# Wider attention matmuls: one score matmul per unit, and transposed-score units regrouped by key tile with matching exp and causal-select views

A Trainium2 kernel in raw Bass, reviewed for correctness before it was run.

## The reference

~~~python
import numpy as np
import jax
import jax.numpy as jnp
def _softmax(x, axis=-1):
    return jax.nn.softmax(x, axis=axis)
def _gelu(x):
    return jax.nn.gelu(x, approximate=True)
def _silu(x):
    return jax.nn.silu(x)
def _sigmoid(x):
    return jax.nn.sigmoid(x)
def _layernorm(x, axis=-1, eps=1e-05):
    m = jnp.mean(x, axis=axis, keepdims=True)
    v = jnp.var(x, axis=axis, keepdims=True)
    return (x - m) / jnp.sqrt(v + eps)
def _scatter_add(tgt, idx, src, axis=0):
    return tgt.at[idx].add(src)
def _segment_sum(src, seg, n):
    return jax.ops.segment_sum(src, seg, n)
kernel_name = 'mk_seq_preln_d2_jaxref_r8_522aa0'
def setup_inputs(seed: int=0):
    np.random.seed(seed)
    _w = jnp.asarray
    def _L0_attn_setup():
        import jax, jax.numpy as jnp
        import numpy as np
        import math
        B, N, D, H = (1, 512, 128, 16)
        HS = D // H
        NEG_INF = -10000.0
        key = jax.random.key(seed)
        k1, k2, k3, k4, k5 = jax.random.split(key, 5)
        return {'encodings': jax.random.normal(k1, (B, N, D), dtype=jnp.float32), 'attn_W': jax.random.normal(k2, (D, 3 * D), dtype=jnp.float32) * 0.02, 'attn_b': jax.random.normal(k3, (3 * D,), dtype=jnp.float32) * 0.02, 'out_W': jax.random.normal(k4, (D, D), dtype=jnp.float32) * 0.02, 'out_b': jax.random.normal(k5, (D,), dtype=jnp.float32) * 0.02}
    _L0_attn_in = _L0_attn_setup()
    def _L0_ffn_setup():
        import jax, jax.numpy as jnp
        import numpy as np
        B, T, D, H, E = (4, 256, 128, 256, 8)
        TOP_K = int(E * 0.25)
        key = jax.random.key(seed)
        ks = jax.random.split(key, 6)
        x = jax.random.normal(ks[0], (B, T, D), dtype=jnp.float32)
        gate = jax.random.normal(ks[1], (D, E), dtype=jnp.float32)
        W1 = jax.random.normal(ks[2], (E, D, H), dtype=jnp.float32) * D ** (-0.5)
        b1 = jnp.zeros((E, H), dtype=jnp.float32)
        W2 = jax.random.normal(ks[3], (E, H, D), dtype=jnp.float32) * H ** (-0.5)
        b2 = jnp.zeros((E, D), dtype=jnp.float32)
        return {'x': x, 'gate': gate, 'W1': W1, 'b1': b1, 'W2': W2, 'b2': b2}
    _L0_ffn_in = _L0_ffn_setup()
    def _L1_attn_setup():
        import jax, jax.numpy as jnp
        import numpy as np
        B, S, D, H = (2, 256, 128, 16)
        HD = D // H
        key = jax.random.key(seed)
        k0, k1, k2 = jax.random.split(key, 3)
        return {'x': jax.random.normal(k0, (B, S, D), jnp.float32), 'qkv_w': jax.random.normal(k1, (D, 3 * D), jnp.float32) / np.sqrt(D).astype(np.float32), 'qkv_b': jnp.zeros((3 * D,), jnp.float32), 'out_w': jax.random.normal(k2, (D, D), jnp.float32) / np.sqrt(D).astype(np.float32), 'out_b': jnp.zeros((D,), jnp.float32)}
    _L1_attn_in = _L1_attn_setup()
    def _L1_ffn_setup():
        import jax, jax.numpy as jnp
        import numpy as np
        NUM_EXPERTS = 8
        TOP_K = 2
        key = jax.random.key(seed)
        ks = jax.random.split(key, 5)
        B, L, E, H, N = (2, 256, 128, 256, NUM_EXPERTS)
        return {'x': jax.random.normal(ks[0], (B, L, E), dtype=jnp.float32), 'gate_kernel': jax.random.normal(ks[1], (E, N), dtype=jnp.float32) / np.sqrt(E), 'w0_kernel': jax.random.normal(ks[2], (N, E, H), dtype=jnp.float32) / np.sqrt(E), 'w1_kernel': jax.random.normal(ks[3], (N, E, H), dtype=jnp.float32) / np.sqrt(E), 'wo_kernel': jax.random.normal(ks[4], (N, H, E), dtype=jnp.float32) / np.sqrt(H)}
    _L1_ffn_in = _L1_ffn_setup()
    _d = {'L0_attn_encodings': _L0_attn_in['encodings'], 'L0_attn_attn_W': _L0_attn_in['attn_W'], 'L0_attn_attn_b': _L0_attn_in['attn_b'], 'L0_attn_out_W': _L0_attn_in['out_W'], 'L0_attn_out_b': _L0_attn_in['out_b'], 'L0_ffn_gate': _L0_ffn_in['gate'], 'L0_ffn_W1': _L0_ffn_in['W1'], 'L0_ffn_b1': _L0_ffn_in['b1'], 'L0_ffn_W2': _L0_ffn_in['W2'], 'L0_ffn_b2': _L0_ffn_in['b2'], 'L1_attn_qkv_w': _L1_attn_in['qkv_w'], 'L1_attn_qkv_b': _L1_attn_in['qkv_b'], 'L1_attn_out_w': _L1_attn_in['out_w'], 'L1_attn_out_b': _L1_attn_in['out_b'], 'L1_ffn_gate_kernel': _L1_ffn_in['gate_kernel'], 'L1_ffn_w0_kernel': _L1_ffn_in['w0_kernel'], 'L1_ffn_w1_kernel': _L1_ffn_in['w1_kernel'], 'L1_ffn_wo_kernel': _L1_ffn_in['wo_kernel']}
    _x0 = _d['L0_attn_encodings']
    _d['L0_attn_encodings'] = jax.random.normal(jax.random.fold_in(jax.random.key(seed), 1), (32, 256, 128), dtype=_x0.dtype)
    del _x0
    return _d
def reference(L0_attn_encodings, L0_attn_attn_W, L0_attn_attn_b, L0_attn_out_W, L0_attn_out_b, L0_ffn_gate, L0_ffn_W1, L0_ffn_b1, L0_ffn_W2, L0_ffn_b2, L1_attn_qkv_w, L1_attn_qkv_b, L1_attn_out_w, L1_attn_out_b, L1_ffn_gate_kernel, L1_ffn_w0_kernel, L1_ffn_w1_kernel, L1_ffn_wo_kernel):
    def _L0_attn_ref(encodings, attn_W, attn_b, out_W, out_b):
        import jax, jax.numpy as jnp
        import numpy as np
        import math
        B, N, D, H = (1, 512, 128, 16)
        HS = D // H
        NEG_INF = -10000.0
        b, n, d = encodings.shape
        qkv = encodings @ attn_W + attn_b
        qkv = qkv.reshape(b, n, H, 3 * HS).transpose(0, 2, 1, 3)
        q, k, v = jnp.split(qkv, 3, axis=-1)
        scores = jnp.einsum('bhki,bhqi->bhkq', k, q) / math.sqrt(HS)
        mask = jnp.arange(n)[:, None] <= jnp.arange(n)[None, :]
        scores = jnp.where(mask, scores, jnp.float32(NEG_INF))
        prob = jax.nn.softmax(scores, axis=2)
        combined = jnp.einsum('bhkq,bhkl->bhql', prob, v)
        out = combined.transpose(0, 2, 1, 3).reshape(b, n, d)
        return out @ out_W + out_b
    def _L0_ffn_ref(x, gate, W1, b1, W2, b2):
        import jax, jax.numpy as jnp
        import numpy as np
        B, T, D, H, E = (4, 256, 128, 256, 8)
        TOP_K = int(E * 0.25)
        raw_gate = jax.nn.softmax(jnp.einsum('btd,de->bte', x, gate), axis=-1)
        topk_scores, topk_idx = jax.lax.top_k(raw_gate, TOP_K)
        mask = jax.nn.one_hot(topk_idx, E, dtype=raw_gate.dtype).sum(axis=-2)
        gate_topk = mask * raw_gate
        gate_topk = gate_topk / jnp.maximum(gate_topk.sum(axis=-1, keepdims=True), 1e-12)
        h = jax.nn.relu(jnp.einsum('btd,edh->beth', x, W1) + b1[None, :, None, :])
        expert_out = jnp.einsum('beth,ehd->betd', h, W2) + b2[None, :, None, :]
        out = jnp.einsum('bte,betd->btd', gate_topk, expert_out)
        return out
    def _L1_attn_ref(x, qkv_w, qkv_b, out_w, out_b):
        import jax, jax.numpy as jnp
        import numpy as np
        B, S, D, H = (2, 256, 128, 16)
        HD = D // H
        b, s, d = x.shape
        h, hd = (H, d // H)
        scale = 1.0 / np.sqrt(hd).astype(np.float32)
        qkv = (x @ qkv_w + qkv_b).reshape(b, s, 3, h, hd)
        q, k, v = (qkv[:, :, 0], qkv[:, :, 1], qkv[:, :, 2])
        logits = jnp.einsum('bqhd,bkhd->bhqk', q, k)
        causal_mask = jnp.triu(jnp.ones((s, s), bool), 1)
        logits = jnp.where(causal_mask, -jnp.inf, logits) * scale
        att = jax.nn.softmax(logits, axis=-1)
        out = jnp.einsum('bhqk,bkhd->bqhd', att, v).reshape(b, s, d)
        return out @ out_w + out_b
    def _L1_ffn_ref(x, gate_kernel, w0_kernel, w1_kernel, wo_kernel):
        import jax, jax.numpy as jnp
        import numpy as np
        NUM_EXPERTS = 8
        TOP_K = 2
        B, L, E = x.shape
        gate_logits = jnp.einsum('ble,en->bln', x, gate_kernel)
        top_k_weights, top_k_indices = jax.lax.top_k(gate_logits, TOP_K)
        softmax_probs = jax.nn.softmax(top_k_weights.astype(jnp.float32), axis=-1)
        weights = jnp.zeros_like(gate_logits)
        b_idx = jnp.arange(B)[:, None, None]
        l_idx = jnp.arange(L)[:, None]
        weights = weights.at[b_idx, l_idx, top_k_indices].set(softmax_probs)
        layer_w0 = jnp.einsum('ble,neh->blnh', x, w0_kernel)
        layer_w1 = jnp.einsum('ble,neh->blnh', x, w1_kernel)
        layer_mult = jax.nn.silu(layer_w0) * layer_w1
        intermediate = jnp.einsum('blnh,nhe->blne', layer_mult, wo_kernel)
        output = jnp.einsum('blne,bln->ble', intermediate, weights)
        return output
    x = L0_attn_encodings
    x = x + _L0_attn_ref(_layernorm(x, axis=-1), L0_attn_attn_W, L0_attn_attn_b, L0_attn_out_W, L0_attn_out_b)
    x = x + _L0_ffn_ref(_layernorm(x, axis=-1), L0_ffn_gate, L0_ffn_W1, L0_ffn_b1, L0_ffn_W2, L0_ffn_b2)
    x = x + _L1_attn_ref(_layernorm(x, axis=-1), L1_attn_qkv_w, L1_attn_qkv_b, L1_attn_out_w, L1_attn_out_b)
    x = x + _L1_ffn_ref(_layernorm(x, axis=-1), L1_ffn_gate_kernel, L1_ffn_w0_kernel, L1_ffn_w1_kernel, L1_ffn_wo_kernel)
    return x
_drawn_inputs = setup_inputs
def setup_inputs(seed=0):
    import zlib
    import numpy as np
    out = dict(_drawn_inputs(seed))
    spreads = {'L0_ffn_b1': (0.0, 0.1),
     'L0_ffn_b2': (0.0, 0.1),
     'L1_attn_qkv_b': (0.0, 0.1),
     'L1_attn_out_b': (0.0, 0.1)}
    factors = {'L0_attn_attn_b': 2.913}
    for name, (base, spread) in spreads.items():
        noise = np.random.default_rng([zlib.crc32(name.encode()), seed]).standard_normal(out[name].shape)
        drawn = base * np.exp(spread * noise) if base else spread * noise
        out[name] = jnp.asarray(drawn.astype(out[name].dtype))
    for name, factor in factors.items():
        out[name] = (out[name] * factor).astype(out[name].dtype)
    return out
~~~

## The kernel before

This version passed the check below.

Parts that the change does not touch are left out, as marked.

~~~python
from contextlib import ExitStack
import concourse.bass as bass
from concourse import mybir
ALU = mybir.AluOpType
ACT = mybir.ActivationFunctionType
AX = mybir.AxisListType
F32 = mybir.dt.float32
F32R = mybir.dt.float32r
BF16 = mybir.dt.bfloat16
P = 128
D = 128
SEQ = 256
TILES = SEQ // P
HEADS = 16
HD = D // HEADS
GROUPS = 4
SLOTS = HEADS // GROUPS
EXPERTS = 8
HID = 256
CHUNKS = HID // P
EPS = 1e-5
SCALE = float(HD) ** -0.5
FILL = -10000.0
FLOOR = -FILL / SCALE
NEG = -1e30
RING = 3
VG, VC = 137, 32
VW = GROUPS * VG
UNITS = 3 * GROUPS
class Batch:
    def __init__(self, least, loop, count):
# ... lines 32 to 34 left out
        self.number = self.least if loop is None else loop * RING + least
        self.ring = self.least % RING
        self.turn = self.least // RING if loop is None else loop + least // RING
def pipeline(eng, count, deepest, step):
# ... lines 39 to 48 left out
def build(nc, w, x_dram, out_dram):
    BATCHES = x_dram.shape[0]
    with ExitStack() as ctx:
        def sb(name, shape, dt=F32):
            return ctx.enter_context(nc.sbuf_tensor(name, shape, dt))
        def sem(name):
            return ctx.enter_context(nc.semaphore(name))
        X = sb("X", [P, BATCHES * TILES, D])
        kz = sb("kz", [P, RING, HEADS, SEQ], F32R)
        q_stack = sb("q_stack", [P, RING, GROUPS, SEQ], F32R)
        k_stack = sb("k_stack", [P, RING, GROUPS, SEQ], F32R)
        probs = sb("probs", [P, GROUPS, SLOTS, 3 * P])
        v_pad = sb("v_pad", [P, RING, TILES, VW])
        qk_hi = sb("qk_hi", [P, 2, SEQ], F32R)
# ... lines 63 to 76 left out
        c_fill = sb("c_fill", [P, RING, TILES, HEADS])
        c_u = sb("c_u", [P, RING, TILES * SLOTS, GROUPS, HD + 1])
        o_rows = sb("o_rows", [P, 2, SEQ])
        o_sum = sb("o_sum", [P, TILES * SLOTS, GROUPS, HD + 1])
        o_rden = sb("o_rden", [P, TILES * SLOTS * GROUPS])
        o_norm = sb("o_norm", [P, TILES, D])
        o_t = sb("o_t", [P, SEQ])
        ident = sb("ident", [P, P])
        ident_b = sb("ident_b", [P, P], BF16)
        mask_b = sb("mask_b", [P, SLOTS, P], BF16)
        later = sb("later", [P, 2, P])
        sel = sb("sel", [P, 4, GROUPS, P], F32R)
        sel_f = probs[:, 0, :, :].rearrange("p a b -> p (a b)")[:, 0:GROUPS * P].rearrange("p (g o) -> p g o", g=GROUPS)
        one_rows = sb("one_rows", [P, HEADS])
        w_raw = sb("w_raw", [P, 2, 3, D])
# ... lines 92 to 109 left out
        g_rows = sb("g_rows", [P, SEQ])
        raw_up = probs[:, 0:2, :, :].rearrange("p a b c -> p (a b c)")[:, 0:EXPERTS * HID]
        hid = probs[:, 2, :, :].rearrange("p a b -> p (a b)")[:, 0:2 * CHUNKS * SEQ].rearrange("p (a c t) -> p a c t", a=2, c=CHUNKS)
        silu = probs[:, 3, :, :].rearrange("p a b -> p (a b)")[:, 0:2 * CHUNKS * SEQ].rearrange("p (a c t) -> p a c t", a=2, c=CHUNKS)
        kz_flat = kz[:, :, :, :].rearrange("p a b c -> p (a b c)")
        NUP = EXPERTS * HID
        up_w = [kz_flat[:, i * NUP:(i + 1) * NUP] for i in range(4)]
        ps = ctx.enter_context(nc.psum_tensor("ps", [P, 8, 512], F32))
        BS, BT, BO, BA, BB, BR = (0, 1), (2, 3), 4, 5, 6, 7
        U0, U1, BY, BTR, BG = (0, 1), (2, 3), (4, 5), 6, 7
        names = """ln_mv rstd_ok xn_ok t_ps xt_hi_ok xt_lo_ok qk_ps qk_hi_ok qk_lo_ok e_ps ks_ok qs_ok
            v_ps v_ok s_ps s_max m_ok mt_ps m_rep st_ps p_exp p_sel pv_ok o_rows_ok ot_ps o_norm_ok
            t2_ps o_t_ok y_ps x_ok u_ps c_ok cu_ok os_ok b_ok st_ok ag_ok nm_ok mh_ok rd_ok""".split()
        S = {n: sem("a_" + n) for n in names}
        fnames = """ln_mv rstd_ok xn_ok t_ps xt_hi_ok xt_lo_ok lg_ps t_ok e_ok g_ok gt_ps gr_ok y9_ps y9_ok
            up_ps silu_ok hid_ok y_ps x_ok st_ok ag_ok top""".split()
        F = {n: sem("f_" + n) for n in fnames}
# ... lines 127 to 145 left out
        def one_tile(b, t):
            return X[:, b.number * TILES + t, :]
        def v_view(r, kt, n):
            return v_pad[:, r, kt, :].rearrange("p (g x) -> p g x", g=GROUPS)[:, :, 0:SLOTS * VC]\
                .rearrange("p g (c y) -> p g c y", c=SLOTS)[:, :, :, 0:n]
        TURNS = [(BATCHES - r + RING - 1) // RING for r in range(RING)]
        TOP = 15
        FIRST = 4
# ... lines 154 to 156 left out
        def _(sp):
# ... lines 158 to 171 left out
            for layer in range(2):
                base = layer * BATCHES
                def step(at):
                    b = at(0)
                    if b.exists:
# ... lines 177 to 180 left out
                        for part in range(3):
                            for c in range(SLOTS):
                                row = 32 * part + HD * c
                                dst = kz[row:row + HD, b.ring, :, :].rearrange("p (g c) t -> p g c t", c=SLOTS)[:, :, c, :]
                                sp.dma_start(dst.bitcast(F32), k_stack[row:row + HD, b.ring, :, :].bitcast(F32))\
                                  .then_inc(kz_in[b.ring], 16)
                pipeline(sp, BATCHES, 4, step)
                sp.wait_ge(S["x_ok"], BATCHES * (layer + 1))
                sp.dma_start(w_down[:, :, :, :], w["down"][layer].rearrange("e (c p) d -> p e c d", p=P)).then_inc(w_ffn_in, 16)
                for i, up in enumerate(w["up"][layer]):
                    if i:
                        sp.wait_ge(up_split, 4)
# ... lines 193 to 200 left out
        def _(pool):
# ... lines 202 to 210 left out
            nc.gpsimd.tensor_copy(ident_b[:, :], ident[:, :]).then_inc(masks_ok, 1)
            for kind, parts in enumerate(((0, 1), (2,), (0, 2), (1,))):
                if kind:
                    pool.wait_ge(sel_ok, kind)
                link(nc.gpsimd.memset(sel_f, 0.0))
                for part in parts:
                    for g in range(GROUPS):
                        view = sel_f[:, g, 32 * part:32 * part + 32]
                        ins = nc.gpsimd.affine_select(out=view, in_=view, compare_op=ALU.not_equal, fill=1.0,
                                                      base=-32 * g, pattern=[[-1, 32]], channel_multiplier=1)
                ins.then_inc(sel_f_ok, 1)
            link(nc.gpsimd.memset(mask_b[:, :, :], 0.0))
            nc.gpsimd.affine_select(out=mask_b[:, :, :], in_=mask_b[:, :, :], compare_op=ALU.is_ge, fill=NEG,
                                    base=0, pattern=[[0, SLOTS], [-1, P]], channel_multiplier=1).then_inc(masks_ok, 1)
            link(nc.gpsimd.memset(later[:, :, :], 1.0))
            nc.gpsimd.affine_select(out=later[:, 0, :], in_=later[:, 0, :], compare_op=ALU.is_gt, fill=0.0,
                                    base=0, pattern=[[-1, P]], channel_multiplier=1).then_inc(masks_ok, 1)
            link(nc.gpsimd.memset(floor1[:, :], FLOOR))
            nc.gpsimd.affine_select(out=floor1[:, :], in_=floor1[:, :], compare_op=ALU.not_equal, fill=3e38,
                                    base=-(P - 1), pattern=[[0, 1]], channel_multiplier=1).then_inc(masks_ok, 1)
            link(nc.gpsimd.memset(one_rows[:, :], 1.0))
            link(nc.gpsimd.affine_select(out=one_rows[:, :], in_=one_rows[:, :], compare_op=ALU.is_ge, fill=0.0,
                                         base=-96, pattern=[[-2, HEADS]], channel_multiplier=1))
            nc.gpsimd.affine_select(out=one_rows[:, :], in_=one_rows[:, :], compare_op=ALU.is_ge, fill=0.0,
                                    base=97, pattern=[[2, HEADS]], channel_multiplier=-1).then_inc(masks_ok, 1)
            for layer in range(2):
                base = layer * BATCHES
                if layer:
                    pool.wait_ge(F["x_ok"], BATCHES * EXPERTS)
                for r in range(RING):
                    ins = nc.gpsimd.memset(kz[:, r, :, :].bitcast(F32), 0.0)
                ins.then_inc(kz_zero, 1)
                def rstd_of(b, M):
                    after(pool, M["ln_mv"], b, 1, 1, base)
                    nc.gpsimd.tensor_tensor(rstd[:, :], var_eps[:, :], minus_half[:, :], ALU.pow).then_inc(M["rstd_ok"], 1)
                def select_unit(b, g, kind):
                    after(pool, S["p_exp"], b, UNITS, 3 * g + kind + 1, base)
                    pool.sem_inc(pool_passed)
                    view = probs[:, g, :, kind * P:(kind + 1) * P]
                    nc.gpsimd.affine_select(out=view, in_=view, compare_op=ALU.is_ge, fill=0.0, base=0,
                                            pattern=[[0, SLOTS], [1, P]], channel_multiplier=-1).then_inc(S["p_sel"], 1)
                def step(at):
                    b0, b2, b3 = at(0), at(2), at(3)
                    if b0.exists:
                        rstd_of(b0, S)
                    for slot in range(12):
                        if slot == 2 and b0.exists:
                            after(pool, S["xn_ok"], b0, 1, 1, base)
                            nc.gpsimd.tensor_tensor(tiles(b0), tiles(b0), b_out[:, layer, :].unsqueeze(1).broadcast_to([P, TILES, D]),
                                                    ALU.add).then_inc(S["b_ok"], 1)
                        b, u = (b2, slot - 9) if slot >= 9 else (b3, slot + 3)
                        if b.exists and u % 3 != 1:
                            select_unit(b, u // 3, u % 3)
                pipeline(pool, BATCHES, 4, step)
                def fstep(at):
                    b0 = at(0)
                    if b0.exists:
                        rstd_of(b0, F)
                        after(pool, F["t_ok"], b0, 1, 1, base)
                        nc.gpsimd.tensor_tensor(gt["e"][:, :, :], base_e[:, :, :], gt["t"][:, :, :], ALU.pow).then_inc(F["e_ok"], 1)
                pipeline(pool, BATCHES, 2, fstep)
        @block.scalar
        def _(act):
            def norm_t_hi(b, M, base):
                after(act, M["t_ps"], b, 1, 1, base)
                nc.scalar.activation(xt_hi[:, b.ring, :], ps[:, BB if M is S else BTR, 0:SEQ], ACT.Copy).then_inc(M["xt_hi_ok"], 1)
            for layer in range(2):
                base = layer * BATCHES
                act.wait_ge(masks_ok, 5)
                act.wait_ge(w_attn[layer], 64)
                act.wait_ge(consts_dve, 1)
                act.wait_ge(kz_zero, layer + 1)
                for r in range(RING):
                    ins = nc.scalar.activation(kz[96:P, r, :, :], one_rows[96:P, :].unsqueeze(2).broadcast_to([32, HEADS, SEQ]), ACT.Copy)
                ins.then_inc(kz_ok, 1)
                def step(at):
                    b0, b2, b3, b4 = at(0), at(2), at(3), at(4)
                    for slot in range(12):
                        if slot == 0 and b4.exists:
                            after(act, S["pv_ok"], b4, GROUPS, GROUPS, base)
                            after(act, S["ot_ps"], at(5), 1, 1, base)
                            nc.scalar.activation(o_rows[:, :, :].rearrange("p a t -> p (a t)"), ps[:, BO, :], ACT.Copy)\
# ... lines 293 to 306 left out
                                ins = nc.scalar.activation(qk_hi[:, t, :], ps[:, BA, t * SEQ:(t + 1) * SEQ], ACT.Identity, bias=b_qk[:, layer, t:t + 1])
                            ins.then_inc(S["qk_hi_ok"], 1)
                        if slot in (6, 8, 9, 10) and b0.exists:
                            e = (6, 8, 9, 10).index(slot)
                            after(act, S["e_ps"], b0, 4, e + 1, base)
                            dst = (k_stack if e < 2 else q_stack)[:, b0.ring, 2 * (e % 2):2 * (e % 2) + 2, :]
                            if e == 0:
                                p = at(RING)
                                if p.exists:
                                    act.wait_ge(kz_in[p.ring], (p.turn + (layer * TURNS[p.ring] + 1)) * 192)
                            if e == 2:
                                after(act, S["st_ps"], at(RING), UNITS, UNITS, base)
                            nc.scalar.activation(dst, ps[:, BA if e % 2 == 0 else BB, :].rearrange("p (g t) -> p g t", g=2), ACT.Copy)\
                              .then_inc(S["ks_ok" if e < 2 else "qs_ok"], 1)
                        if slot == 7 and b2.exists:
                            after(act, S["mt_ps"], b2, 1, 1, base)
                            after(act, S["s_ps"], b2, UNITS, UNITS, base)
                            nc.scalar.activation(q_stack[96:P, b2.ring, :, :], ps[96:P, BB, 0:SEQ].unsqueeze(1).broadcast_to([32, GROUPS, SEQ]), ACT.Copy)\
                              .then_inc(S["m_rep"], 1)
                            if layer == 0:
                                after(act, S["cu_ok"], at(2 + RING), 1, 1, base)
                                nc.scalar.activation(c_fill[:, b2.ring, :, :], neg_m[:, b2.ring, :, :], ACT.Exp, bias=fill_bias[:, :], scale=SCALE)\
                                  .then_inc(S["c_ok"], 1)
                        b, u = (b2, slot - 9) if slot >= 9 else (b3, slot + 3)
                        if b.exists:
                            g, kind = u // 3, u % 3
                            after(act, S["st_ps"], b, UNITS, u + 1, base)
                            p = at(3) if slot >= 9 else at(4)
                            if kind == 0:
                                after(act, S["pv_ok"], p, GROUPS, g + 1, base)
                            nc.scalar.activation(probs[:, g, :, kind * P:(kind + 1) * P], ps[:, BT[u % 2], :].rearrange("p (c q) -> p c q", c=SLOTS), ACT.Exp, scale=SCALE)\
                              .then_inc(S["p_exp"], 1)
                pipeline(act, BATCHES, 4, step)
                def fstep(at):
                    b0, b1 = at(0), at(1)
                    for slot in range(8):
                        if slot == 2 and b0.exists:
                            norm_t_hi(b0, F, base)
                        if slot == 7 and b0.exists and layer == 0:
                            after(act, F["gt_ps"], b0, 1, 1, base)
                            nc.scalar.activation(g_rows[:, :], ps[:, BG, 0:SEQ], ACT.Copy).then_inc(F["gr_ok"], 1)
                        if b1.exists:
                            e = slot
                            after(act, F["up_ps"], b1, EXPERTS, e + 1, base)
                            if layer == 0:
                                if e >= 2:
                                    after(act, F["y_ps"], b1, EXPERTS, e - 1, base)
                                else:
                                    after(act, F["y_ps"], at(2), EXPERTS, EXPERTS - 1 + e, base)
                                for ch in range(CHUNKS):
                                    ins = nc.scalar.activation(hid[:, e % 2, ch, :], ps[:, U0[e % 2], ch * SEQ:(ch + 1) * SEQ], ACT.Relu, bias=b_up[:, e, ch:ch + 1])
                                ins.then_inc(F["hid_ok"], 1)
                            else:
                                if e >= 2:
                                    after(act, F["hid_ok"], b1, EXPERTS, e - 1, base)
                                else:
                                    after(act, F["hid_ok"], at(2), EXPERTS, EXPERTS - 1 + e, base)
                                nc.scalar.activation(silu[:, e % 2, :, :].rearrange("p c t -> p (c t)"), ps[:, U0[e % 2], :], ACT.Silu).then_inc(F["silu_ok"], 1)
                act.wait_ge(w_gate_in, 64)
                act.wait_ge(up_split, 2 if layer == 0 else 6)
                pipeline(act, BATCHES, 2, fstep)
        @block.tensor
        def _(pe):
            pe.wait_ge(masks_ok, 5)
            pe.wait_ge(sel_ok, 4)
            for layer in range(2):
                base = layer * BATCHES
                pe.wait_ge(w_attn[layer], 64)
                pe.wait_ge(consts_dve, 1)
                def turn_norm(b, M, bank):
                    after(pe, M["xn_ok"], b, 1, 1, base)
                    for t in range(TILES):
                        ins = nc.tensor.transpose(ps[:, bank, t * P:(t + 1) * P], xn[:, t, :], ident[:, :])
                    ins.then_inc(M["t_ps"], 1)
                def step(at):
                    b0, b1, b2, b3, b4 = (at(i) for i in range(5))
                    for slot in range(12):
                        b, u = (b1, slot - 6) if slot >= 6 else (b2, slot + 6)
                        if b.exists:
                            g, kind = u // 3, u % 3
                            qt, kt = (0, 1, 1)[kind], (0, 0, 1)[kind]
                            if u == 0:
                                if b.least == 0:
                                    pe.wait_ge(kz_ok, layer + 1)
                                pe.wait_ge(kz_in[b.ring], (b.turn + (layer * TURNS[b.ring] + 1)) * 192)
                                after(pe, S["qs_ok"], b, 2, 2, base)
                            if u >= 2:
                                after(pe, S["s_max"], b, UNITS, u - 1, base)
                            else:
                                after(pe, S["s_max"], at(2), UNITS, UNITS - 1 + u, base)
                            bank = ps[:, BS[u % 2], :]
                            if kind != 1:
                                nc.tensor.matmul(bank, ident_b[:, :], mask_b[:, :, :].rearrange("p c k -> p (c k)"), start=True, stop=False, skip_group_check=True)
                            for c in range(SLOTS):
                                ins = nc.tensor.matmul(bank[:, c * P:(c + 1) * P], q_stack[:, b.ring, g, qt * P:(qt + 1) * P],
                                                       kz[:, b.ring, g * SLOTS + c, kt * P:(kt + 1) * P], start=(kind == 1), stop=True, skip_group_check=True)
                            ins.then_inc(S["s_ps"], 1)
                        if slot == 7 and b2.exists:
                            after(pe, S["m_ok"], b2, 1, 1, base)
                            after(pe, S["xt_lo_ok"], b0, 1, 1, base)
                            for t in range(TILES):
                                ins = nc.tensor.transpose(ps[:, BB, t * P:(t + 1) * P], m_pad[:, t, :].bitcast(F32), ident[:, :])
                            ins.then_inc(S["mt_ps"], 1)
                        b, u = (b2, slot - 9) if slot >= 9 else (b3, slot + 3)
                        if b.exists:
                            g, kind = u // 3, u % 3
                            qt, kt = (0, 1, 1)[kind], (0, 0, 1)[kind]
                            if u == 0:
                                after(pe, S["m_rep"], b, 1, 1, base)
                            if u >= 2:
                                after(pe, S["p_exp"], b, UNITS, u - 1, base)
                            else:
                                after(pe, S["p_exp"], at(3), UNITS, UNITS - 1 + u, base)
                            for c in range(SLOTS):
                                ins = nc.tensor.matmul(ps[:, BT[u % 2], c * P:(c + 1) * P], kz[:, b.ring, g * SLOTS + c, kt * P:(kt + 1) * P],
                                                       q_stack[:, b.ring, g, qt * P:(qt + 1) * P], start=True, stop=True, skip_group_check=True)
                            ins.then_inc(S["st_ps"], 1)
                        if slot in (2, 5, 8, 11) and b3.exists:
                            g = (slot - 2) // 3
                            after(pe, S["p_sel"], b3, 2 * GROUPS, 2 * g + 2, base)
                            if g == 0:
                                after(pe, S["v_ok"], b3, 1, 1, base)
                                after(pe, S["o_rows_ok"], b4, 1, 1, base)
                            col = 0 if g < 3 else SEQ
                            for kt in range(TILES):
                                for c in range(SLOTS):
                                    lo = g * P + c * VC if g < 3 else 3 * VG + c * VC
                                    ins = nc.tensor.matmul(ps[32 * c:32 * c + 32, BO, col + kt * P:col + SEQ], v_pad[:, b3.ring, kt, lo:lo + 32],
                                                           probs[:, g, c, 0:SEQ] if kt == 0 else probs[:, g, c, SEQ:3 * P],
                                                           start=(kt == 0 and g in (0, 3)), stop=(kt == 1), skip_group_check=True)
                            ins.then_inc(S["pv_ok"], 1)
                        if slot == 1 and b4.exists:
                            after(pe, S["o_rows_ok"], b4, 1, 1, base)
                            after(pe, S["x_ok"], at(5), 1, 1, base)
                            for half in range(2):
                                for t in range(TILES):
                                    ins = nc.tensor.transpose(ps[:, BR, (2 * half + t) * P:(2 * half + t + 1) * P], o_rows[:, half, t * P:(t + 1) * P], ident[:, :])
                            ins.then_inc(S["ot_ps"], 1)
                        if slot == 3 and b4.exists:
                            after(pe, S["o_norm_ok"], b4, 1, 1, base)
                            for t in range(TILES):
                                ins = nc.tensor.transpose(ps[:, BR, t * P:(t + 1) * P], o_norm[:, t, :], ident[:, :])
                            ins.then_inc(S["t2_ps"], 1)
                        if slot == 5 and b4.exists:
                            after(pe, S["o_t_ok"], b4, 1, 1, base)
                            for t in range(TILES):
                                ins = nc.tensor.matmul(ps[:, BR, SEQ + t * P:SEQ + (t + 1) * P], o_t[:, t * P:(t + 1) * P], w_out[:, layer, :], start=True, stop=True, skip_group_check=True)
                            ins.then_inc(S["y_ps"], 1)
                        if slot == 1 and b1.exists:
                            after(pe, S["qs_ok"], b1, 2, 2, base)
                            after(pe, S["xt_lo_ok"], b1, 1, 1, base)
                            for t in range(TILES):
                                for j, (a, ww) in enumerate(((xt_hi, w_hi), (xt_lo, w_hi), (xt_hi, w_lo))):
                                    ins = nc.tensor.matmul(ps[:, BB, t * P:(t + 1) * P], a[:, b1.ring, t * P:(t + 1) * P], ww[:, layer, 2, :], start=(j == 0), stop=(j == 2), skip_group_check=True)
                            ins.then_inc(S["v_ps"], 1)
                        if slot == 2 and b0.exists:
                            after(pe, S["v_ok"], b1, 1, 1, base)
                            turn_norm(b0, S, BB)
                        if slot == 4 and b0.exists:
# ... lines 466 to 471 left out
                            for t in range(2):
                                for j, (a, ww) in enumerate(((xt_hi, w_hi), (xt_lo, w_hi), (xt_hi, w_lo))):
                                    ins = nc.tensor.matmul(ps[:, BA, t * SEQ:(t + 1) * SEQ], ww[:, layer, t, :], a[:, b0.ring, :], start=(j == 0), stop=(j == 2), skip_group_check=True)
                            ins.then_inc(S["qk_ps"], 1)
                        if slot in (6, 8, 9, 10) and b0.exists:
# ... lines 477 to 486 left out
                            for g2 in range(2):
                                g = 2 * (e % 2) + g2
                                for part, src in enumerate((qk_hi, qk_lo)):
                                    ins = nc.tensor.matmul(ps[:, BA if e % 2 == 0 else BB, g2 * SEQ:(g2 + 1) * SEQ], sel[:, 2 * (e >= 2) + part, g, :], src[:, t, :],
                                                           start=(part == 0), stop=(part == 1), skip_group_check=True)
                            ins.then_inc(S["e_ps"], 1)
                        if slot == 11 and b2.exists and layer == 0:
                            after(pe, S["v_ok"], b2, 1, 1, base)
                            after(pe, S["qs_ok"], b0, 2, 1, base)
                            for t, kt, m, first in ((0, 0, 0, True), (0, 1, 1, False), (1, 1, 0, True)):
                                vv = v_view(b2.ring, kt, HD + 1)
                                ins = nc.tensor.matmul(ps[:, BA, t * 144:(t + 1) * 144], later[:, m, :], vv, start=first, stop=(kt == 1), skip_group_check=True)
                            ins.then_inc(S["u_ps"], 1)
                pipeline(pe, BATCHES, 4, step)
# ... lines 501 to 505 left out
                def fstep(at):
                    b0, b1, b2 = at(0), at(1), at(2)
                    for slot in range(8):
                        if slot == 0 and b1.exists and layer == 0:
                            after(pe, F["gr_ok"], b1, 1, 1, base)
                            for t in range(TILES):
                                ins = nc.tensor.matmul(ps[:, BG, SEQ + t * P:SEQ + (t + 1) * P], g_rows[:, t * P:(t + 1) * P], b_down[:, :], start=True, stop=True, skip_group_check=True)
                            ins.then_inc(F["y9_ps"], 1)
                        if b1.exists:
# ... lines 515 to 522 left out
                            for k in range(ups):
                                bank = (U0, U1)[k][e % 2]
                                for ch in range(CHUNKS):
                                    for j, (a, ww) in enumerate(((xt_hi, up_w[2 * k]), (xt_lo, up_w[2 * k]), (xt_hi, up_w[2 * k + 1]))):
                                        ins = nc.tensor.matmul(ps[:, bank, ch * SEQ:(ch + 1) * SEQ], ww[:, e * HID + ch * P:e * HID + (ch + 1) * P], a[:, b1.ring, :], start=(j == 0), stop=(j == 2), skip_group_check=True)
                            ins.then_inc(F["up_ps"], 1)
                        b, e = (b1, slot - 1) if slot else (b2, EXPERTS - 1)
                        if b.exists:
# ... lines 531 to 535 left out
                            for t in range(TILES):
                                for ch in range(CHUNKS):
                                    ins = nc.tensor.matmul(ps[:, BY[e % 2], t * P:(t + 1) * P], hid[:, e % 2, ch, t * P:(t + 1) * P], w_down[:, e, ch, :], start=(ch == 0), stop=(ch == 1), skip_group_check=True)
                            ins.then_inc(F["y_ps"], 1)
                        if slot == 2 and b0.exists:
                            after(pe, F["xt_lo_ok"], b1, 1, 1, base)
                            turn_norm(b0, F, BTR)
                        if slot == 4 and b0.exists:
# ... lines 544 to 548 left out
                            for t in range(TILES):
                                for j, (a, ww) in enumerate(((xt_hi, gate_hi), (xt_lo, gate_hi), (xt_hi, gate_lo))):
                                    ins = nc.tensor.matmul(ps[:, BG, t * EXPERTS:(t + 1) * EXPERTS], a[:, b0.ring, t * P:(t + 1) * P], ww[:, layer, :], start=(j == 0), stop=(j == 2), skip_group_check=True)
                            ins.then_inc(F["lg_ps"], 1)
                        if slot == 7 and b0.exists and layer == 0:
                            after(pe, F["g_ok"], b0, 1, 1, base)
                            for t in range(TILES):
                                ins = nc.tensor.transpose(ps[:, BG, t * P:(t + 1) * P], g_pad[:, b0.ring, t, :], ident[:, :])
                            ins.then_inc(F["gt_ps"], 1)
                pipeline(pe, BATCHES, 2, fstep)
        @block.vector
        def _(dve):
# ... lines 561 to 574 left out
            ins.then_inc(consts_dve, 1)
            for kind in range(4):
                dve.wait_ge(sel_f_ok, kind + 1)
                nc.vector.tensor_copy(sel[:, kind, :, :], sel_f).then_inc(sel_ok, 1)
            chain = [1]
            def link(ins):
# ... lines 581 to 591 left out
            for layer in range(2):
# ... lines 593 to 612 left out
                def norm_t_lo(b, M):
                    after(dve, M["xt_hi_ok"], b, 1, 1, base)
                    nc.vector.tensor_tensor(xt_lo[:, b.ring, :], ps[:, BB if M is S else BTR, 0:SEQ], xt_hi[:, b.ring, :].bitcast(F32), ALU.subtract).then_inc(M["xt_lo_ok"], 1)
                def step(at):
                    b0, b1, b2, b3, b4 = (at(i) for i in range(5))
                    for slot in range(12):
# ... lines 619 to 624 left out
                        if slot == 0 and b3.exists and layer == 0:
                            after(dve, S["u_ps"], b3, 1, 1, base)
                            after(dve, S["c_ok"], b3, 1, 1, base)
                            for t in range(TILES):
                                out = c_u[:, b3.ring, t * SLOTS:(t + 1) * SLOTS, :, :]
                                ins = nc.vector.tensor_tensor(out, ps[:, BA, t * 144:(t + 1) * 144].rearrange("p (g c r) -> p c g r", g=GROUPS, c=SLOTS),
                                                              c_fill[:, b3.ring, t, :].rearrange("p (g c) -> p c g", g=GROUPS).unsqueeze(3).broadcast_to([P, SLOTS, GROUPS, HD + 1]), ALU.mult)
                            ins.then_inc(S["cu_ok"], 1)
                        if slot == 6 and b2.exists:
                            nm, m = neg_max[:, b2.ring, :, :], neg_m[:, b2.ring, :, :]
                            after(dve, S["s_max"], b2, UNITS, UNITS, base)
                            if layer == 0:
# ... lines 637 to 648 left out
                        if b.exists:
                            g, kind = u // 3, u % 3
                            after(dve, S["s_ps"], b, UNITS, u + 1, base)
                            nc.vector.tensor_reduce(neg_max[:, b.ring, kind, g * SLOTS:(g + 1) * SLOTS], ps[:, BS[u % 2], :].rearrange("p (c k) -> p c k", c=SLOTS),
                                                    AX.X, ALU.max, negate=True).then_inc(S["s_max"], 1)
                        if slot == 1 and b0.exists:
                            after(dve, S["t_ps"], b1, 1, 1, base)
                            norm_of(b0, S)
                        if slot == 2 and b1.exists:
                            after(dve, S["v_ps"], b1, 1, 1, base)
                            after(dve, S["pv_ok"], at(1 + RING), GROUPS, GROUPS, base)
                            for t in range(TILES):
                                ins = nc.vector.tensor_tensor(v_view(b1.ring, t, HD), ps[:, BB, t * P:(t + 1) * P].rearrange("p (g c r) -> p g c r", g=GROUPS, c=SLOTS),
                                                              b_v[:, layer, :].rearrange("p (g c r) -> p g c r", g=GROUPS, c=SLOTS), ALU.add)
                            ins.then_inc(S["v_ok"], 1)
                        if slot == 2 and b4.exists:
                            after(dve, S["ot_ps"], b4, 1, 1, base)
                            if layer == 0:
                                for part, gg in ((0, slice(0, 3)), (1, slice(3, 4))):
                                    src = ps[:, BR, part * SEQ:(part + 1) * SEQ].rearrange("p (a b) -> p a b", b=32)[:, :, 0:9 * (3 if part == 0 else 1)]
                                    ins = nc.vector.tensor_tensor(o_sum[:, :, gg, :].rearrange("p a g r -> p a (g r)"), src, c_u[:, b4.ring, :, gg, :].rearrange("p a g r -> p a (g r)"), ALU.add)
                                ins.then_inc(S["os_ok"], 1)
                            after(dve, S["os_ok"], b4, 1, 1, base)
# ... lines 672 to 694 left out
                def fstep(at):
                    b0, b1, b2 = at(0), at(1), at(2)
                    for slot in range(8):
# ... lines 698 to 702 left out
                        if b.exists:
# ... lines 704 to 706 left out
                            for t in range(TILES):
                                ins = nc.vector.scalar_tensor_tensor(out=one_tile(b, t), in0=ps[:, BY[e % 2], t * P:(t + 1) * P], scalar=g_pad[:, b.ring, t, e:e + 1],
                                                                     in1=one_tile(b, t), op0=ALU.mult, op1=ALU.add)
                            ins.then_inc(F["x_ok"], 1)
# ... lines 711 to 727 left out
                def top_two(b):
# ... lines 729 to 756 left out
                    assert count[0] == TOP
                    nc.vector.tensor_tensor(g_pad[:, b.ring, :, 0:EXPERTS], gt["we"][:, :, :], wide(gs["rsum"]), ALU.mult).then_inc(F["g_ok"], 1)
                pipeline(dve, BATCHES, 2, fstep)
def kernel(**inputs):
# ... lines 761 to 765 left out
    def dram(name, a):
        a = _np.ascontiguousarray(a)
        arrays[name] = a
        return nc.dram_tensor(name, a.shape, mybir.dt.from_np(a.dtype), kind="ExternalInput").ap()
# ... lines 770 to 788 left out
    out = nc.dram_tensor("out", x.shape, F32, kind="ExternalOutput").ap()
# ... lines 790 to 793 left out
~~~

## The change

The change cuts the number of attention matmuls by streaming wider moving operands. Each score unit becomes one 512-column matmul over the four heads of a group. The transposed-score units are regrouped so that key tile 0 is done for two heads at a time over all 256 queries, and key tile 1 for four heads over the last 128. The exp destinations and the causal selects follow the new grouping, while the layout of `probs` that the value matmuls read stays the same.

~~~diff
--- before.py
+++ after.py
@@ -245,9 +245,9 @@
                     nc.gpsimd.tensor_tensor(rstd[:, :], var_eps[:, :], minus_half[:, :], ALU.pow).then_inc(M["rstd_ok"], 1)
                 def select_unit(b, g, kind):
                     after(pool, S["p_exp"], b, UNITS, 3 * g + kind + 1, base)
                     pool.sem_inc(pool_passed)
-                    view = probs[:, g, :, kind * P:(kind + 1) * P]
+                    view = probs[:, g, :, (kind - 1) * SEQ:(kind - 1) * SEQ + P]
                     nc.gpsimd.affine_select(out=view, in_=view, compare_op=ALU.is_ge, fill=0.0, base=0,
                                             pattern=[[0, SLOTS], [1, P]], channel_multiplier=-1).then_inc(S["p_sel"], 1)
                 def step(at):
                     b0, b2, b3 = at(0), at(2), at(3)
@@ -258,9 +258,9 @@
                             after(pool, S["xn_ok"], b0, 1, 1, base)
                             nc.gpsimd.tensor_tensor(tiles(b0), tiles(b0), b_out[:, layer, :].unsqueeze(1).broadcast_to([P, TILES, D]),
                                                     ALU.add).then_inc(S["b_ok"], 1)
                         b, u = (b2, slot - 9) if slot >= 9 else (b3, slot + 3)
-                        if b.exists and u % 3 != 1:
+                        if b.exists and u % 3:
                             select_unit(b, u // 3, u % 3)
                 pipeline(pool, BATCHES, 4, step)
                 def fstep(at):
                     b0 = at(0)
@@ -333,9 +333,10 @@
                             after(act, S["st_ps"], b, UNITS, u + 1, base)
                             p = at(3) if slot >= 9 else at(4)
                             if kind == 0:
                                 after(act, S["pv_ok"], p, GROUPS, g + 1, base)
-                            nc.scalar.activation(probs[:, g, :, kind * P:(kind + 1) * P], ps[:, BT[u % 2], :].rearrange("p (c q) -> p c q", c=SLOTS), ACT.Exp, scale=SCALE)\
+                            dst = (probs[:, g, 0:2, 0:SEQ], probs[:, g, 2:4, 0:SEQ], probs[:, g, :, SEQ:3 * P])[kind]
+                            nc.scalar.activation(dst, ps[:, BT[u % 2], :].rearrange("p (c q) -> p c q", q=SEQ if kind < 2 else P), ACT.Exp, scale=SCALE)\
                               .then_inc(S["p_exp"], 1)
                 pipeline(act, BATCHES, 4, step)
                 def fstep(at):
                     b0, b1 = at(0), at(1)
@@ -396,12 +397,10 @@
                                 after(pe, S["s_max"], at(2), UNITS, UNITS - 1 + u, base)
                             bank = ps[:, BS[u % 2], :]
                             if kind != 1:
                                 nc.tensor.matmul(bank, ident_b[:, :], mask_b[:, :, :].rearrange("p c k -> p (c k)"), start=True, stop=False, skip_group_check=True)
-                            for c in range(SLOTS):
-                                ins = nc.tensor.matmul(bank[:, c * P:(c + 1) * P], q_stack[:, b.ring, g, qt * P:(qt + 1) * P],
-                                                       kz[:, b.ring, g * SLOTS + c, kt * P:(kt + 1) * P], start=(kind == 1), stop=True, skip_group_check=True)
-                            ins.then_inc(S["s_ps"], 1)
+                            nc.tensor.matmul(bank, q_stack[:, b.ring, g, qt * P:(qt + 1) * P], kz[:, b.ring, g * SLOTS:(g + 1) * SLOTS, kt * P:(kt + 1) * P],
+                                             start=(kind == 1), stop=True, skip_group_check=True).then_inc(S["s_ps"], 1)
                         if slot == 7 and b2.exists:
                             after(pe, S["m_ok"], b2, 1, 1, base)
                             after(pe, S["xt_lo_ok"], b0, 1, 1, base)
                             for t in range(TILES):
@@ -409,18 +408,19 @@
                             ins.then_inc(S["mt_ps"], 1)
                         b, u = (b2, slot - 9) if slot >= 9 else (b3, slot + 3)
                         if b.exists:
                             g, kind = u // 3, u % 3
-                            qt, kt = (0, 1, 1)[kind], (0, 0, 1)[kind]
                             if u == 0:
                                 after(pe, S["m_rep"], b, 1, 1, base)
                             if u >= 2:
                                 after(pe, S["p_exp"], b, UNITS, u - 1, base)
                             else:
                                 after(pe, S["p_exp"], at(3), UNITS, UNITS - 1 + u, base)
-                            for c in range(SLOTS):
-                                ins = nc.tensor.matmul(ps[:, BT[u % 2], c * P:(c + 1) * P], kz[:, b.ring, g * SLOTS + c, kt * P:(kt + 1) * P],
-                                                       q_stack[:, b.ring, g, qt * P:(qt + 1) * P], start=True, stop=True, skip_group_check=True)
+                            heads, kt = (range(2), range(2, 4), range(4))[kind], kind // 2
+                            for j, c in enumerate(heads):
+                                n = SEQ - kt * P
+                                ins = nc.tensor.matmul(ps[:, BT[u % 2], j * n:(j + 1) * n], kz[:, b.ring, g * SLOTS + c, kt * P:(kt + 1) * P],
+                                                       q_stack[:, b.ring, g, kt * P:], start=True, stop=True, skip_group_check=True)
                             ins.then_inc(S["st_ps"], 1)
                         if slot in (2, 5, 8, 11) and b3.exists:
                             g = (slot - 2) // 3
                             after(pe, S["p_sel"], b3, 2 * GROUPS, 2 * g + 2, base)
~~~

## The check

The check is the build for the chip, then a run in the instruction-level simulator with its race detector on. The run must end, and the outputs must be finite and agree with the reference within bounds. The ways it can end:

A. it passes
B. a data race: two accesses to the same memory (SBUF, PSUM or DRAM) that nothing orders, a PSUM bank conflict among them
C. a semaphore race: a wait that different increments can meet, or an increment or clear that is not ordered with a wait and can change what the wait sees
D. deadlock or hang: instructions wait on each other for ever, whether the build finds the cycle, the simulator stops, or the run times out
E. NaN or inf turns up in an output or on the way
F. wrong values: finite, but they differ from the reference by more than the check allows
G. a read of memory that was never written or still holds another tile's data, or an access out of bounds
H. the build refuses the kernel: no space, an operand or instruction that the hardware rules do not allow, or a check of the builder such as low-precision accumulation
I. the chip stops the program with an error

## The review, before the run

**Layout of `probs`.** This is the riskiest part.
- The PV matmuls still read `probs[:, g, c, 0:SEQ]` as key tile 0 over all queries, and `SEQ:3 * P` as key tile 1 over queries 128–255.
- Kind 0 writes heads 0–1, columns 0–255. Kind 1 writes heads 2–3, columns 0–255. Kind 2 writes all four heads, columns 256–383.
- The union is the whole group, so nothing is read unwritten.
- On PE, `kt = kind // 2` gives 0, 0, 1 and `n = SEQ - kt * P` gives 256, 256, 128. Every unit fills exactly 512 columns of its `BT` bank.
- The moving slice `q_stack[:, b.ring, g, kt * P:]` has length 256 or 128, as needed.
- The ACT rearrange with `q=SEQ if kind < 2 else P` gives [P,2,256] or [P,4,128], which match the three destinations.

**Causal select.**
- Units with `u % 3` equal to 1 or 2 are selected.
- Kind 1 takes columns 0–127 of all four heads, the diagonal block of key tile 0. It waits for `p_exp` to reach 3g+2, which covers both half-group exps.
- Kind 2 takes columns 256–383 and waits for 3g+3.
- The predicate is still query minus key ≥ 0 on a [SLOTS, P] view. Columns 128–255 need no mask.
- As before, the diagonal is exponentiated unmasked and then zeroed, so there is no new overflow.

**Counts.**
- There are still 12 `s_ps`, 12 `st_ps` and 12 `p_exp` per batch, and two `p_sel` per group. The PV wait `2 * g + 2` holds.
- `pool_passed` still rises by 8 per batch. Its first rise in each group now comes after unit 1, not unit 0. No waiter on it is visible, and the exp code shown has none.

**Reuse of `probs`.**
- For the exp units, ACT waits on `pv_ok` for the previous batch only at kind 0. Kinds 1 and 2 follow on the same engine, and that wait covers the whole group.
- PV waits on `p_sel`, so Pool's in-place writes are also finished.
- The FFN overlays (`hid`, `silu`, `raw_up`) are ordered by PE program order through `st_ps`, and by `x_ok`, as before. `sel_f` is closed off by `sel_ok`.

**PSUM.**
- `BT[u % 2]` is rewritten after `p_exp` of unit u−2, and `BS[u % 2]` after `s_max` of unit u−2.
- For score kinds 0 and 2, the mask matmul opens the bank and the single wide matmul accumulates with start false. For kind 1 the wide matmul itself starts the bank. The Trainium skill (PSUM page) says such a start clears the written bits of the whole bank. Here the same matmul rewrites the whole bank, so no partial sum is lost.

**Operand legality.**
- The score moving operand is `kz[:, b.ring, g * SLOTS:(g + 1) * SLOTS, kt * P:(kt + 1) * P]`, shape [P,4,128] with row step 256, into a flat 512-column output.
- A multi-dimensional moving view into a flat output already passes in the `later`/`v_view` matmul, where 4×4×9 goes into 144.
- 512 columns is exactly one bank and the moving limit stated in the Trainium skill (TensorE page).
- The output order c·128+k agrees with the `(c k)` view in the DVE reduce.
- The F32R dtypes are unchanged, although this is the first 512-wide F32R matmul and the first strided one.

**Deadlock.**
- Pool now waits for unit 4 at slot 1 instead of unit 3 at slot 0, ahead of its `xn_ok` wait at slot 2.
- Unit 4 needs PE slot 1 and ACT slot 1. Neither needs this step's `b_ok`.
- At slots 10–11 the selects need only units 1 and 2. PV of that group comes at slot 2 of the next step. No cycle appears.

**Ring buffers.** `q_stack` rows 96–127 are replaced only after all 12 `s_ps`. `q_stack` itself is refilled after all 12 `st_ps`. Both counts still cover every read.

**Numerics.** Each dot product has the same operands and the same contraction rows. Only the grouping of columns changes.

**Least trusted place.** The wide strided F32R score matmul comes first, as a question of builder rules. The unseen use of `pool_passed` comes second.

Chances: A 0.87, B 0.03, C 0.01, D 0.02, E 0.01, F 0.03, G 0.01, H 0.02, I 0.00.

Forecast: A

## The result

The version passed the check.

## Which parts matter

Each of these was run through the same check:

- the change without its part at lines 249 to 249 (from `view = probs[:, g, :, kind * P:(kind + 1) * P]`) of the kernel before: gave wrong values ("output 0 (32, 256, 128): relative error 1.984e-01 (under 2e-2 is asked for); farthest at (10, 0, 86): -0.35874828696250916 for 4.539405822753906")
- the change without its part at lines 400 to 403 (from `for c in range(SLOTS):`) of the kernel before: passed the check

## Why

**Layout of `probs`.** The value matmuls were not changed. They read `probs[:, g, c, 0:SEQ]` as key tile 0 against 256 queries and `probs[:, g, c, SEQ:3 * P]` as key tile 1 against the last 128.

The new destinations cover exactly that. Kind 0 fills heads 0–1 and kind 1 heads 2–3, both in columns 0–255. Kind 2 fills all four heads in columns 256–383. On PE, `kt = kind // 2` and `n = SEQ - kt * P` give two outputs of 256 columns or four of 128, so every unit fills its 512-column bank.

**The causal select.** Only two blocks of `probs` straddle the diagonal: columns 0–127 and columns 256–383. The new view starts at `(kind - 1) * SEQ`, which is 0 for kind 1 and 256 for kind 2.

The run with the old view put back decides how much this line matters: wrong values, relative error 1.984e-01. The old expression gives the same 256 for kind 2, so only kind 1 differs. It would select columns 128–255, where all of key tile 0 lies in the past of the queries. Valid weights would be zeroed there, while future keys in columns 0–127 would stay.

**When the select may run.** Columns 0–127 of all four heads are complete only after two exp units. For kind 1 the wait is `3 * g + kind + 1`, that is 3g+2, so both halves are written. Selecting at kind 0 would have waited for 3g+1 only, with heads 2–3 still to be written. That slip is not run.

**Select before value matmul.** The guard `u % 3` keeps two selects per group, so the wait of PE for `2 * g + 2` on `p_sel` still matches. The second select has waited for 3g+3 exps. PE is thereby ordered after all three exps of the group, including columns 128–255, which Pool does not touch.

**Reuse by the next batch.** For the exp units, ACT waits on `pv_ok` only `if kind == 0`. Kinds 1 and 2 follow on the same engine, and the count `g + 1` means that group g of the previous batch has been read whole. The wider kind 0 write is therefore covered too.

**Score matmul.** The single matmul streams four heads into `bank` in the order c·128+k, which the reduce reads as `(c k)`. With kinds 0 and 2 it adds onto the mask matmul; with kind 1 it starts the bank itself.

The run that kept the four narrow matmuls also passed. Both forms are thus accepted, and the rest of the change does not depend on the wide one. The full version's pass shows that the builder takes the strided 512-column `F32R` operand.

**Transposed units in PSUM.** Each output is one matmul with `start=True` and `stop=True` on its own columns. A later start in the same bank can spoil no partial sum, because none is open.

**Not settled.** The PE regrouping and the exp destinations were not tried apart. Any waiter on `pool_passed` lies in lines left out. Its count stays at eight per batch. No run shown measures speed.

## On a chip

The pass does not show how much time the wider matmuls save, nor how `F32R` products round on silicon; nothing shown covers the rounding. PSUM bits from an earlier kernel should do no harm in the changed units, because the Trainium skill (PSUM page) says a matmul flagged as first of its group clears them over its bank in the quadrants it writes, and each changed group opens with a start, from the mask matmul or its own.

## The review in hindsight

The forecast of A was right. The deciding step was the layout check: the union of the three exp destinations against the two slices that the value matmuls read, followed by the select. The review found that kind 1 "takes columns 0–127 of all four heads, the diagonal block of key tile 0" and that its wait of 3g+2 "covers both half-group exps". The run with the old view put back confirms that this view carries the result.

The ranking is not consistent. The review opens by calling the layout of `probs` "the riskiest part", yet closes with the wide score matmul as the least trusted place. Of the two parts run separately, putting back the four narrow score matmuls changed nothing in the outcome, while the select view broke the values. The doubt about builder rules was fair to raise: the code alone does not settle it, and the run with the narrow matmuls does not test it. The pass of the full version does. The review also did not work out what the old view would have selected for kind 1, which would have shown how sensitive that line is.

## What to carry to other kernels

When units of work are regrouped but the buffer they fill keeps its layout, write out which rows and columns each unit now writes, and compare the union with what the unchanged reader slices. Then redo every in-place step between writer and reader: its view must follow the data, and its wait must cover all the units that now make up that view. Here a mask view left at the old offset gave finite but wrong values. Merging narrow matmuls into one that fills the same bank in the same column order passed in either form.
